# A change to a kernel

A Trainium2 kernel in raw Bass. Each change is traced through the code before it is run; then its result is given, and at the end why.

## The inputs

From the reference program:

~~~python
kernel_name = 'mk_audio_tower_d1_tok_audfeat512_r4_428c8b'
~~~

The reference program's inputs, by name, type and shape:

~~~text
x: float32 [16, 512, 128]
L0_tok_W0: float32 [128, 1024]
L0_tok_b0: float32 [128]
L0_tok_pos0: float32 [1, 127, 128]
L0_tok_W1: float32 [128, 2048]
L0_tok_b1: float32 [128]
L0_tok_pos1: float32 [1, 63, 128]
L0_tok_W2: float32 [128, 4096]
L0_tok_b2: float32 [128]
L0_tok_pos2: float32 [1, 31, 128]
L0_tok_scale_emb: float32 [3, 128]
L0_attn_w_qkv: float32 [384, 128]
L0_attn_w_agg: float32 [128, 128]
L0_attn_b_agg: float32 [128]
L0_ffn_expert_weights: float32 [1024, 2]
L0_ffn_expert_indices: int32 [1024, 2]
L0_ffn_w1: float32 [8, 128, 512]
L0_ffn_w2: float32 [8, 512, 128]
~~~

## The kernel

This version passes the check below. Parts that the changes do not touch are left out, as marked.

~~~python
from contextlib import ExitStack
import concourse.bass as bass
from concourse import mybir
F32 = mybir.dt.float32
F32R = mybir.dt.float32r
I32 = mybir.dt.int32
U32 = mybir.dt.uint32
ALU = mybir.AluOpType
ACT = mybir.ActivationFunctionType
AX_X = mybir.AxisListType.X
P = 128
BATCH, CTX = 16, 512
# ... lines 13 to 15 left out
N = sum(N_SCALE)
N0 = 104
N1 = N - N0
TILE_N = (N0, N1)
NE = N + 1
NB = -(-N // 32)
TAPS = sum(PATCHES)
# ... lines 23 to 28 left out
PHASES = 4
T_FFN, TOP_K, EXPERTS, FFN = 1024, 2, 8, 512
FC = FFN // P
N_TILES = T_FFN * TOP_K // P + EXPERTS - 1
FFN_B = -(-T_FFN // N)
FJ = 2 * FFN_B
COLS = FJ * TOP_K
def ffn_rows(b, t):
    return max(0, min(TILE_N[t], T_FFN - N * b - N0 * t))
FFN_TILES = [(b, t) for b in range(FFN_B) for t in range(2) if ffn_rows(b, t)]
def table(b, t):
# ... lines 40 to 46 stand in the diff
ROUND = max(ROUND_TILES)
TILES_BEFORE = [sum(ROUND_TILES[:n]) for n in range(ROUNDS + 1)]
assert TILES_BEFORE[-1] == N_TILES
WT_PARTS = ((0, 2), (2, 4), (4, 6), (6, 8), (8, 16), (16, 24), (24, 32), (32, 40), (40, 48), (48, 56))
X_SUBS = (2, 2)
X_PARTS = (tuple((0, 0, ph, ph + 1) for ph in range(PHASES))
           + tuple((g, sub, ph, ph + 2) for g, sub in ((0, 1), (1, 0), (1, 1)) for ph in (0, 2)))
def unit(scale, g, b0, nb):
    return scale, g, ((0, N_SCALE[scale], b0, nb),)
# ... lines 56 to 64 left out
LAST_ZEROS = (3, 3)
FIRSTS = (0, 1, 2, 0)
SECOND = (1, 2, 0, 1)
C_IDENT, C_TRI, C_ONES, C_IOTA = 0, P, 2 * P, 3 * P
C_THR = C_IOTA + COLS * EXPERTS
C_LT = C_THR + P
# ... lines 71 to 78 stand in the diff
    return c % PHASES * 2 + c // PHASES if scale == 0 else TAP_AT[scale] + c
def steps_of(u):
    scale, g, pieces = UNITS[u]
    if u == 0:
        return [(u, k, i, c) for ph in range(PHASES) for k in range(3) for c in (ph, ph + PHASES)
                for i in range(len(pieces))]
# ... lines 85 to 87 left out
def unit_ends():
    ends, at = {}, 0
    for c in sorted(PLAN):
        for half in range(2):
            much = sum(PLAN[c][3:] if half else PLAN[c][:3])
            for s in LEFT[at:at + much]:
                if s == steps_of(s[0])[-1]:
                    assert s is LEFT[at + much - 1], (c, half, s)
                    ends[(c, half)] = s[0]
            at += much
    assert at == len(LEFT), (at, len(LEFT))
# ... lines 99 to 103 left out
def x_parts_for(g, piece, taps):
    first, n, b0, nb = piece
    size = GROUP // X_SUBS[g]
    subs = range(b0 // size, (b0 + nb - 1) // size + 1)
# ... lines 108 to 110 left out
def build(nc, x0, x1, wt, pos, bias, wqkv, wagg, bagg, consts, ew, ei, w1, w2, z0, out):
    with ExitStack() as ctx:
        def sb(name, shape, dt=F32):
            return ctx.enter_context(nc.sbuf_tensor(name, shape, dt))
        def sem(name):
            return ctx.enter_context(nc.semaphore(name))
# ... lines 117 to 122 left out
        c_sb = sb("c_sb", [P, C_END])
# ... lines 124 to 141 left out
        probs = sb("probs", [P, 2, HALF, 2, NE])
        o_raw = sb("o_raw", [P, 2, NB, 32])
        warm = {ACT.Exp: sb("warm_exp", [P, 1]), ACT.Gelu: sb("warm_gelu", [P, 1])}
        o_tok = sb("o_tok", [P, 2, NB, 32])
        rden = sb("rden", [P, 2, NB])
        o_sb = sb("o_sb", [P, NB, 2, DH])
# ... lines 148 to 157 stand in the diff
        lt_t = sb("lt_t", [P, EXPERTS, EXPERTS])
        base_e = sb("base_e", [P, EXPERTS])
        end_e = sb("end_e", [P, EXPERTS])
        base_s = sb("base_s", [P, EXPERTS])
        slot_f = sb("slot_f", [P, COLS])
        slot_u = sb("slot_u", [P, COLS], U32)
        te_f = sb("te_f", [P, N_TILES])
        te_i = sb("te_i", [P, N_TILES], I32)
        zero = sb("zero", [P, P])
        zs0 = sb("zs0", [P, ROUND, ROW])
        slot_w = sb("slot_w", [P, N_TILES])
# ... lines 169 to 172 left out
        z2 = sb("z2", [P, 2, 2, TOP_K, ROW])
        with nc.sbuf_tensor("counts", [P, 2, COLS, EXPERTS], F32) as counts, \
                nc.sbuf_tensor("onehot", [P, COLS, EXPERTS], F32) as onehot, \
                nc.sbuf_tensor("ahead0", [P, 16 + COLS, EXPERTS], F32) as ahead0, \
                nc.sbuf_tensor("ahead1", [P, 16 + COLS, EXPERTS], F32) as ahead1, \
                nc.sbuf_tensor("rank", [P, COLS, EXPERTS], F32) as rank, \
                nc.sbuf_tensor("cmp_t", [P, EXPERTS, 16], F32) as cmp_t, \
                nc.sbuf_tensor("te_t", [P, N_TILES, EXPERTS], F32) as te_t:
            pass
        ahead = (ahead0, ahead1)
        h1k = sb("h1k", [P, FFN_B, 2, P])
# ... lines 184 to 199 left out
        x_raw, x_hi, x_lo = (x_raw0, x_raw1), (x_hi0, x_hi1), (x_lo0, x_lo1)
        w1_sb = sb("w1_sb", [P, EXPERTS, FFN])
        w2_sb = sb("w2_sb", [P, EXPERTS, FC, P])
        w1_now = sb("w1_now", [P, ROUND, FFN])
        w2_now = sb("w2_now", [P, ROUND, FC, P])
        hidT = sb("hidT", [P, ROUND, FC, P])
# ... lines 206 to 211 stand in the diff
        m_ps = ctx.enter_context(nc.psum_tensor("m_ps", [P, 3, 512], F32))
        e_ps = ctx.enter_context(nc.psum_tensor("e_ps", [P, 512], F32))
        last_probs = w1_sb[:].rearrange("p e f -> p (e f)")[:, 0:2 * HALF * 2 * NE].rearrange(
            "p (b t u n) -> p b t u n", b=2, t=HALF, u=2)
        def q_hi(b):
            return pair_a[:, b % 2, :, 0]
# ... lines 218 to 221 left out
        def k_b(b):
            return pair_b[:, b % 2, :, 0]
        def qk_ps():
            return m_ps[:, 0, 0:2 * N].rearrange("p (w n) -> p w n", w=2)
        def agg_bank(b):
            return e_ps[:, 2 * P:4 * P] if b == BATCH - 2 else m_ps[:, 0, 2 * P:4 * P]
# ... lines 228 to 234 stand in the diff
        idx_in, ew_in = sem("idx_in"), sem("ew_in")
        x_in = [sem(f"x_in{m}") for m in range(len(X_PARTS))]
        wt_in = [sem(f"wt_in{s}") for s in range(len(WT_PARTS))]
        w1_in, w2_in = sem("w1_in"), sem("w2_in")
        zero_set, z_cleared = sem("zero_set"), sem("z_cleared")
        pads_set, psum_set = sem("pads_set"), sem("psum_set")
        consts_r = sem("consts_r")
# ... lines 242 to 258 left out
        agg_done, h1_ready = sem("agg_done"), sem("h1_ready")
        stored = [sem(f"stored{i}") for i in range(2)]
# ... lines 261 to 264 left out
        eps2_added, rstd2_ready, z2_ready = sem("eps2_added"), sem("rstd2_ready"), sem("z2_ready")
        z2_twice, idx_ready, slot_w_ready = sem("z2_twice"), sem("idx_ready"), sem("slot_w_ready")
        scattered = [sem(f"scattered{i}") for i in range(2)]
        zs_turned, zsT_ready = sem("zs_turned"), sem("zsT_ready")
        zs_in = [sem(f"zs_in{i}") for i in range(2)]
        w1_ready, w2_ready, hid_done, hidT_ready = sem("w1_ready"), sem("w2_ready"), sem("hid_done"), sem("hidT_ready")
# ... lines 271 to 277 stand in the diff
            def load_wt(n):
                lo, hi = WT_PARTS[n]
                sp.dma_start(w_raw[:, lo:hi], wt[:, lo:hi]).then_inc(wt_in[n], 16)
            def load_x(m):
                g, sub, p0, p1 = X_PARTS[m]
                sp.dma_start(x_raw[g][:, sub, p0:p1], x_of[g][:, sub, p0:p1]).then_inc(x_in[m], 16)
# ... lines 284 to 291 left out
            sp.dma_start(comb[:], pos).then_inc(small_in, 16)
            sp.dma_start(bias_sb[:], bias).then_inc(small_in, 16)
            sp.dma_start(ei_sb[:], ei).then_inc(idx_in, 16)
            sp.dma_start(c_sb[:], consts).then_inc(consts_in, 16)
            sp.dma_start(wqkv_sb[:].rearrange("p w n -> p (w n)"), wqkv.rearrange("p w n -> p (w n)")).then_inc(wqkv_in, 16)
            sp.dma_start(bagg_sb[:], bagg).then_inc(agg_in, 16)
            sp.dma_start(wagg_sb[:], wagg).then_inc(agg_in, 16)
# ... lines 299 to 302 left out
            sp.dma_start(ew_sb[:], ew).then_inc(ew_in, 16)
            sp.dma_start(z_dram, z0).then_inc(z_cleared, 16)
            def load_experts(lo, hi):
                sp.wait_ge(tok_done, units_for(GROUP - 1))
                sp.dma_start(w1_sb[:, lo:hi], w1[lo:hi].rearrange("e h f -> h e f")).then_inc(w1_in, 16)
                sp.dma_start(w2_sb[:, lo:hi], w2[lo:hi].rearrange("e (c p) d -> p e c d", p=P)).then_inc(w2_in, 16)
            def place(b, pair, odd, u, parts):
                half = HALF * DH
                to, of = pair[odd:P:2, b % 2, u], qk[half * u:half * (u + 1), parts]
                sp.dma_start(to.bitcast(F32), of.bitcast(F32)).then_inc(qk_placed[b % 2], 16)
            def place_qk(b):
                sp.wait_ge(qk_hi_ready, b + 1)
                if b < 2:
                    sp.wait_ge(units_set, 2)
                else:
                    sp.wait_ge(s2_done, 2 * b - 2)
                for u in range(2):
                    place(b, pair_a, 0, u, slice(0, 2))
                sp.wait_ge(qk_lo_ready, b + 1)
                for u in range(2):
                    place(b, pair_a, 1, u, slice(0, 4, 3))
# ... lines 324 to 333 stand in the diff
                if b == BATCH - 1:
                    return
                sp.dma_start(out[b][N0:N, :], h1[0:N1, b % 2, 1, :]).then_inc(stored[b % 2], 16)
            def load_zs(n):
                if n == 1:
                    sp.wait_ge(tok_done, len(UNITS))
                elif n >= 2:
                    sp.wait_ge(zs_turned, n - 1)
                    sp.wait_ge(idx_ready, n - 1)
                    sp.wait_ge(slot_w_ready, n - 1)
                sp.dma_start(zs[n % 2][:, 0:ROUND_TILES[n], :],
                             z_dram[TILES_BEFORE[n] * P:TILES_BEFORE[n + 1] * P, :].rearrange("(i p) d -> p i d", p=P)
                             ).then_inc(zs_in[n % 2], 16)
            for c in range(-1, BATCH + 1):
# ... lines 348 to 350 left out
                if 1 <= c <= EXPERTS // 2:
                    load_experts(2 * c - 2, 2 * c)
                if n == -1:
                    for i in range(2):
                        sp.wait_ge(scattered[i], 16 * TOP_K * len([b for b, t in FFN_TILES if b % 2 == i]))
                    load_zs(0)
# ... lines 357 to 371 stand in the diff
            g = nc.gpsimd
            g.memset(zero[:], 0.0).then_inc(zero_set, 1)
            g.memset(eps_t[:], EPS)
            g.memset(mhalf_t[:], -0.5)
            g.memset(qk[:, :, N:NE].bitcast(F32), 0.0)
            g.memset(q_max[:, :, N:NE].bitcast(F32), 0.0)
# ... lines 378 to 384 left out
            def stage1(b):
# ... lines 386 to 388 left out
                g.tensor_tensor(var_eps[:], mv[:, :, 1], eps_t[:], ALU.add).then_inc(eps_added, 1)
                pool.wait_ge(eps_added, b + 1)
                g.tensor_tensor(rstd[:], var_eps[:], mhalf_t[:], ALU.pow).then_inc(rstd_ready, 1)
            def keep_h(b):
                pool.wait_ge(z_ready, b * 2 + 2)
                if b > 3:
                    pool.wait_ge(h1_ready, b - 3)
                g.tensor_tensor(hb[:, b % 4], h_sb[:], bagg_sb[:].unsqueeze(1).to_broadcast([P, 2, P]),
                                ALU.add).then_inc(hb_ready, 1)
            def ffn_rstd(b):
                pool.wait_ge(mv2_ready, 2 * b + 2)
                g.tensor_tensor(var_eps2[:], mv2[:, :, 1], eps_t[:], ALU.add).then_inc(eps2_added, 1)
                pool.wait_ge(eps2_added, b + 1)
                g.tensor_tensor(rstd2[:], var_eps2[:], mhalf_t[:], ALU.pow).then_inc(rstd2_ready, 1)
            def two_rows(b):
                pool.wait_ge(z2_ready, 2 * b + 2)
# ... lines 405 to 414 stand in the diff
                pool.wait_ge(z2_twice, 3 * b + 3)
            def scatter(b, t, k):
                n, col = ffn_rows(b, t), table(b, t) * TOP_K + k
                g.indirect_dma_start(
                    z_dram, bass.IndirectOffsetOnAxis(ap=slot_u[0:n, col:col + 1], axis=0),
                    z2[0:n, b % 2, t, k, :], None).then_inc(scattered[b % 2], 16)
            def lo_x(m):
# ... lines 422 to 424 left out
                g.tensor_tensor(x_lo[g_][:, sub, p0:p1], x_raw[g_][:, sub, p0:p1],
                                x_hi[g_][:, sub, p0:p1].bitcast(F32), ALU.subtract).then_inc(x_lo_ready, 1)
# ... lines 427 to 430 left out
            def scatter_y(n, i):
                if not (0 <= n < ROUNDS and i < ROUND_TILES[n]):
                    return
                if n == ROUNDS - 1:
                    pool.wait_ge(y_last, i + 1)
                else:
# ... lines 437 to 452 stand in the diff
                for i in range(lo, min(hi, ROUND_TILES[n])):
                    e = pool.value_load(te_i[0:1, TILES_BEFORE[n] + i:TILES_BEFORE[n] + i + 1],
                                        min_val=0, max_val=EXPERTS - 1)
                    if n:
                        pool.wait_ge(hid_done, TILES_BEFORE[n - 1] + i + 1)
                    g.tensor_copy(w1_now[:, i, :],
                                  w1_sb[:, bass.ds(e, 1), :].rearrange("p a f -> p (a f)")).then_inc(w1_ready, 1)
            def fetch_w2(n):
                if not 0 <= n < ROUNDS:
                    return
                for i in range(ROUND_TILES[n]):
                    e = pool.value_load(te_i[0:1, TILES_BEFORE[n] + i:TILES_BEFORE[n] + i + 1],
# ... lines 465 to 467 left out
                    g.tensor_copy(w2_now[:, i].rearrange("p c d -> p (c d)"),
                                  w2_sb[:, bass.ds(e, 1), :, :].rearrange("p a c d -> p (a c d)")).then_inc(w2_ready, 1)
            for c in range(-2, BATCH):
# ... lines 471 to 476 left out
                if 0 <= b - 1 < FFN_B - 1:
# ... lines 478 to 482 left out
                if 0 <= b < FFN_B:
# ... lines 484 to 490 left out
                    if b == FFN_B - 1:
# ... lines 492 to 502 left out
                if b == FFN_B - 1:
# ... lines 504 to 512 left out
                    second_scores(c, 1)
                scatter_y(n - 1, 2)
                if n >= 0 and c + 2 < BATCH:
                    keep_h(c + 2)
                if 0 <= b < FFN_B - 1:
                    second_scores(c, 1)
# ... lines 519 to 524 stand in the diff
            def h_copy(b):
                act.wait_ge(h_turned, b + 1)
                if b:
                    act.wait_ge(hb_ready, b)
                    act.wait_ge(z_ready, 2 * b)
                s.copy(h_sb[:], m_ps[:, 1, 0:2 * P].rearrange("p (t d) -> p t d", t=2)).then_inc(h_ready, 1)
# ... lines 531 to 546 left out
            def exps(b, blk):
                n = TILE_N[blk]
# ... lines 549 to 562 left out
            def weigh_y(n):
# ... lines 564 to 566 left out
                if n >= 2:
                    act.wait_ge(y_out[n % 2], 16 * sum(ROUND_TILES[n % 2:n:2]))
                act.wait_ge(slot_w_ready, n + 1)
                for i in range(ROUND_TILES[n]):
                    at = TILES_BEFORE[n] + i
                    s.activation(y_sb[:, n % 2, i, :], e_ps[:, i * P:(i + 1) * P], ACT.Copy,
                                 scale=slot_w[:, at:at + 1]).then_inc(y_ready, 1)
            def last_y(i):
                n, at = ROUNDS - 1, TILES_BEFORE[ROUNDS - 1] + i
                act.wait_ge(y_done, ROUNDS)
                if i == 0:
                    act.wait_ge(y_out[n % 2], 16 * sum(ROUND_TILES[n % 2:n:2]))
                    act.wait_ge(slot_w_ready, n + 1)
                s.activation(y_sb[:, n % 2, i, :], e_ps[:, i * P:(i + 1) * P], ACT.Copy,
                             scale=slot_w[:, at:at + 1]).then_inc(y_last, 1)
            def last_exps(b):
                act.wait_ge(w1_ready, N_TILES)
                for i, (banks, f, blk) in enumerate(zip(SECOND, (0, 0, 1, 1), (0, 1, 0, 1))):
                    n = TILE_N[blk]
# ... lines 586 to 590 left out
            def gelu(n, i):
                if not (0 <= n < ROUNDS and i < ROUND_TILES[n]):
                    return
                act.wait_ge(hid_done, TILES_BEFORE[n] + i + 1)
                s.activation(hidT[:, i].rearrange("p c s -> p (c s)"), e_ps[:] if i % 2 else m_ps[:, 1, :],
                             ACT.Gelu).then_inc(hidT_ready, 1)
            def first_zsT_copy():
                act.wait_ge(zs_turned, 1)
                m = ROUND_TILES[0]
                s.copy(zsT[:, 0:m, :].rearrange("p i s -> p (i s)"), e_ps[:, 0:m * P]).then_inc(zsT_ready, 1)
            def load_table(func):
                s.activation(warm[func][:], c_sb[:, C_ONES:C_ONES + 1], func)
# ... lines 603 to 610 left out
            def counts_copy():
                act.wait_ge(counted, 2)
                s.copy(counts[:].rearrange("p a c e -> p (a c e)"),
                       s_ps[:, 3, 0:2 * COLS * EXPERTS]).then_inc(counts_ready, 1)
# ... lines 615 to 630 left out
            for c in range(-2, BATCH):
# ... lines 632 to 658 left out
                elif 0 <= c + 1 < BATCH:
# ... lines 660 to 678 left out
            act.wait_ge(h1_ready, BATCH + 1)
            s.dma_start(out[BATCH - 1][N0:N, :], h1[0:N1, (BATCH - 1) % 2, 1, :]).then_inc(stored[(BATCH - 1) % 2], 16)
        @block.vector
        def _(dve):
            v = nc.vector
            v.memset(m_ps[:], 0.0).then_inc(psum_set, 1)
            def hT_evac(u):
# ... lines 686 to 688 left out
                at = 0
                for i, (first, n, b0, nb) in enumerate(pieces):
# ... lines 691 to 693 left out
                    ps = bank[:, at:at + n * nb].rearrange("p (s n b) -> p s b n", s=subs, n=n)
                    at += n * nb
                    ins = v.tensor_tensor(
                        hT[:, g, b0:b0 + nb, a:a + n].rearrange("p (s b) n -> p s b n", s=subs), ps,
                        comb[:, a:a + n].unsqueeze(1).unsqueeze(1).to_broadcast([P, subs, nb // subs, n]),
                        ALU.add)
                ins.then_inc(hT_ready, 1)
            def lo_w(n):
                lo, hi = WT_PARTS[n]
                dve.wait_ge(w_hi_ready, n + 1)
                v.tensor_tensor(w_lo[:, lo:hi], w_raw[:, lo:hi], w_hi[:, lo:hi].bitcast(F32),
                                ALU.subtract).then_inc(w_lo_ready, 1)
            def lo_x(m):
                g, sub, p0, p1 = X_PARTS[m]
                dve.wait_ge(x_hi_ready, m + 1)
                v.tensor_tensor(x_lo[g][:, sub, p0:p1], x_raw[g][:, sub, p0:p1],
                                x_hi[g][:, sub, p0:p1].bitcast(F32), ALU.subtract).then_inc(x_lo_ready, 1)
            steps = [0]
            def link(ins):
                steps[0] += 1
                ins.then_inc(route, 1)
                dve.wait_ge(route, steps[0])
            def prepare_consts():
                dve.wait_ge(consts_in, 16)
                v.tensor_copy(ident_r[:], ident).then_inc(consts_r, 1)
            def prepare_comb():
                dve.wait_ge(small_in, 32)
                for i in range(3):
                    cs = comb[:, N_AT[i]:N_AT[i] + N_SCALE[i]]
                    v.tensor_scalar(cs, cs, bias_sb[:, i:i + 1], bias_sb[:, 3 + i:4 + i], ALU.add,
                                    ALU.add).then_inc(comb_ready, 1)
# ... lines 725 to 727 left out
            def route_onehot():
                dve.wait_ge(idx_in, 16)
                link(v.tensor_copy(ei_f[:], ei_sb[:].rearrange("p j k -> p (j k)")))
                v.tensor_tensor(onehot[:], ei_f[:].unsqueeze(2).to_broadcast([P, COLS, EXPERTS]),
                                c_sb[:, C_IOTA:C_IOTA + COLS * EXPERTS].rearrange("p (c e) -> p c e", e=EXPERTS),
                                ALU.is_equal).then_inc(onehot_ready, 1)
            def route_ahead():
                dve.wait_ge(counts_ready, 1)
                link(v.tensor_copy(ahead[0][:, 16:], counts[:, 0]))
                at = 0
                for d in (1, 2, 4, 8, 16):
                    link(v.tensor_tensor(ahead[1 - at][:, 16:], ahead[at][:, 16:],
                                         ahead[at][:, 16 - d:16 + COLS - d], ALU.add))
                    at = 1 - at
            def route_tiles():
                total = ahead[1][:, 15 + COLS, :]
                link(v.tensor_tensor(cmp_t[:], total.unsqueeze(2).to_broadcast([P, EXPERTS, 16]),
                                     c_sb[:, C_THR:C_THR + P].rearrange("p (e m) -> p e m", m=16), ALU.is_gt))
                link(v.tensor_reduce(tiles_e[:], cmp_t[:], AX_X, ALU.add))
                link(v.tensor_tensor(lt_t[:], tiles_e[:].unsqueeze(1).to_broadcast([P, EXPERTS, EXPERTS]),
                                     c_sb[:, C_LT:C_LT + 64].rearrange("p (e f) -> p e f", f=EXPERTS), ALU.mult))
                link(v.tensor_reduce(base_e[:], lt_t[:], AX_X, ALU.add))
# ... lines 750 to 766 stand in the diff
                v.tensor_tensor(te_t[:], end_e[:].unsqueeze(1).to_broadcast([P, N_TILES, EXPERTS]),
                                c_sb[:, C_TILE:C_TILE + N_TILES * EXPERTS].rearrange("p (i e) -> p i e", e=EXPERTS),
                                ALU.is_le)
                link(v.tensor_tensor(rank[:], rank[:], onehot[:], ALU.mult))
                v.tensor_reduce(te_f[:], te_t[:], AX_X, ALU.add)
                link(v.tensor_reduce(slot_f[:], rank[:], AX_X, ALU.add))
# ... lines 773 to 785 left out
            def ln_z(b):
                dve.wait_ge(rstd_ready, b + 1)
                for t in range(2):
                    v.tensor_scalar(z_sb[:, t, :], h_sb[:, t, :], mv[:, t, 0:1], rstd[:, t:t + 1],
                                    ALU.subtract, ALU.mult).then_inc(z_ready, 1)
            def set_units():
                dve.wait_ge(pads_set, 1)
                for u in range(2):
                    v.tensor_copy(pair_b[:, :, u, 0, 0:N],
                                  c_sb[:, C_SEL + P * u:C_SEL + P * u + 1].unsqueeze(1).to_broadcast([P, 2, N])
                                  ).then_inc(units_set, 1)
            def qk_low(b):
# ... lines 798 to 800 left out
                v.tensor_tensor(qk[:, 2:4, 0:N], qk_ps(), qk[:, 0:2, 0:N].bitcast(F32),
                                ALU.subtract).then_inc(qk_lo_ready, 1)
# ... lines 803 to 808 left out
            def maxima(b, blk):
                n = TILE_N[blk]
                dve.wait_ge(s1_done, 2 * b + blk + 1)
                for f in range(2):
                    src = s_ps[0:n, 2 * f:2 * f + 2, 0:2 * NE].rearrange("p t (u n) -> p t u n", u=2)[:, :, :, 0:N]
                    v.tensor_reduce(nmax[0:n, blk, 2 * f:2 * f + 2, MAX_ROW[0]:MAX_ROW[1] + 1:2], src, AX_X, ALU.max,
                                    negate=True).then_inc(max_ready, 1)
            def last_maxima(b):
                for i, (banks, f, blk) in enumerate(zip(FIRSTS, (0, 0, 1, 1), (0, 1, 0, 1))):
                    n = TILE_N[blk]
                    dve.wait_ge(s1_done, 2 * b + i + 1)
                    src = pair_of(banks)[0:n, :, 0:2 * NE].rearrange("p t (u n) -> p t u n", u=2)[:, :, :, 0:N]
                    v.tensor_reduce(nmax[0:n, blk, 2 * f:2 * f + 2, MAX_ROW[0]:MAX_ROW[1] + 1:2], src, AX_X, ALU.max,
                                    negate=True).then_inc(max_ready, 1)
            def take_max(b):
                dve.wait_ge(max_placed, b + 1)
                dve.wait_ge(qk_placed[b % 2], 16 * PLACES * (b // 2 + 1))
                v.tensor_tensor(q_max[:, :, 0:N], q_lo(b)[:, :, 0:N].bitcast(F32),
                                m_ps[:, 2, 0:N].unsqueeze(1).to_broadcast([P, 2, N]), ALU.add).then_inc(max_in, 1)
# ... lines 828 to 834 left out
            def norm(b):
# ... lines 836 to 838 left out
                v.tensor_tensor(o_sb[:].rearrange("p j r d -> p r j d"), o_tok[:, :, :, 0:DH],
                                rden[:].unsqueeze(3).to_broadcast([P, 2, NB, DH]), ALU.mult).then_inc(o_ready, 1)
# ... lines 841 to 844 left out
            def residual(b):
                dve.wait_ge(agg_done, b + 1)
                dve.wait_ge(hb_ready, b + 1)
                if b < FFN_B:
                    dst = h1k[:, b]
                else:
                    dst = h1[:, b % 2]
                    if b - 2 >= FFN_B:
                        dve.wait_ge(stored[b % 2], 32 * ((b - FFN_B) // 2))
                if b < BATCH - 2:
                    dve.wait_ge(v_done, b + 3)
                v.tensor_tensor(dst, agg_bank(b).rearrange("p (t d) -> p t d", t=2), hb[:, b % 4], ALU.add).then_inc(h1_ready, 1)
            def last_pads(b):
# ... lines 858 to 863 stand in the diff
                    v.transpose(o_tok[:, r].rearrange("p j i -> p (j i)"), m_ps[:, r, 0:32 * NB]).then_inc(o_tok_ready, 1)
                    dve.wait_ge(o_tok_ready, b + 1 + r)
                    v.reciprocal(rden[:, r], o_tok[:, r, :, DH]).then_inc(rden_ready, 1)
                    dve.wait_ge(rden_ready, b + 1 + r)
                    v.tensor_tensor(o_sb[:, :, r, :], o_tok[:, r, :, 0:DH],
                                    rden[:, r].unsqueeze(2).to_broadcast([P, NB, DH]), ALU.mult).then_inc(o_ready, 1)
# ... lines 870 to 872 left out
            def last_residual(b):
                dve.wait_ge(stored[b % 2], 32 * ((b - FFN_B) // 2))
                for t in range(2):
                    n = TILE_N[t]
                    dve.wait_ge(agg_done, b + 1 + t)
                    v.tensor_tensor(h1[0:n, b % 2, t, :], s_ps[0:n, t, 0:P], hb[0:n, b % 4, t, :],
                                    ALU.add).then_inc(h1_ready, 1)
            def ffn_stats(b):
                dve.wait_ge(h1_ready, b + 1)
                for t in range(2):
                    v.bn_stats(stats2[:, t, :], h1k[:, b, t, :]).then_inc(stats2_ready, 1)
# ... lines 884 to 886 left out
            def ffn_z(b):
                dve.wait_ge(rstd2_ready, b + 1)
                if b >= 2:
                    dve.wait_ge(scattered[b % 2], 16 * TOP_K * 2 * (b // 2))
                for t in range(2):
                    v.tensor_scalar(z2[:, b % 2, t, 0, 0:P], h1k[:, b, t, :], mv2[:, t, 0:1], rstd2[:, t:t + 1],
                                    ALU.subtract, ALU.mult).then_inc(z2_ready, 1)
            def zsT_evac(n):
                if not 0 <= n < ROUNDS:
                    return
                m = ROUND_TILES[n]
                dve.wait_ge(zs_turned, n + 1)
# ... lines 899 to 906 stand in the diff
            lo_w(4)
            lo_w(5)
            lo_x(4)
            lo_x(5)
            for n in range(6, len(WT_PARTS)):
                lo_w(n)
# ... lines 913 to 921 left out
            for c in range(-2, BATCH + 1):
# ... lines 923 to 927 left out
                elif 0 <= c < BATCH:
                    maxima(c, 0)
                if c == 0:
                    v_copy(0)
                if 0 <= c - 2 < FFN_B:
                    ffn_z(c - 2)
                if 0 < n < ROUNDS:
                    turn(c - 1)
# ... lines 936 to 941 stand in the diff
                    continue
                if c == BATCH - 1:
                    nmaxT_copy(c)
                elif c >= -1:
                    qk_low(c + 1)
# ... lines 947 to 956 left out
                if c == BATCH - 1:
                    last_pads(c)
                if c - 1 >= 0:
                    norm(c - 1)
                if n >= 0 and c + 2 < BATCH:
# ... lines 962 to 969 stand in the diff
                    ln_z(c + 2)
# ... lines 971 to 977 stand in the diff
                    residual(c - 1)
                if c + 2 < BATCH and n > 0:
                    ln_z(c + 2)
                if 0 <= c - 1 < FFN_B:
                    ffn_stats(c - 1)
        @block.tensor
        def _(pe):
            def tok(u, k, i, c):
# ... lines 986 to 991 left out
                first, n, b0, nb = pieces[i]
                st, t = PATCHES[scale] // 2, tap_at(scale, c)
                size = GROUP // X_SUBS[g]
                s0, subs = b0 // size, max(1, nb // size)
# ... lines 996 to 998 left out
                at = sum(piece_cols(p) for p in pieces[:i])
                bank = s_ps[:, u] if u <= FIRST else e_ps
                ms = slice(m0, m0 + (n - 1) * step + 1, step)
                if subs == 1:
                    dst = bank[:, at:at + n * nb].rearrange("p (n b) -> p n b", n=n)
                    src = x_part[:, s0, c % PHASES, ms, :]
                else:
                    dst = bank[:, at:at + n * nb].rearrange("p (s n b) -> p s n b", s=subs, n=n)
                    src = x_part[:, s0:s0 + subs, c % PHASES, ms, :]
                at_piece = [s for s in steps_of(u) if u == 0 or s[2] == i]
                mm = pe.matmul(dst, w_part[:, t, :], src,
# ... lines 1010 to 1012 left out
            def tok_waits(u, k, i, c):
                scale, g, pieces = UNITS[u]
                taps = (c,) if u == 0 else range(PATCHES[scale])
                if k == 0:
                    if u == FIRST:
                        pe.wait_ge(counts_ready, 1)
                    elif i == 0 and u > FIRST + 1:
                        pe.wait_ge(hT_ready, u)
                    pe.wait_ge(x_hi_ready, x_parts_for(g, pieces[i], taps))
                elif k == 1:
# ... lines 1023 to 1035 left out
            def h_turn(b):
# ... lines 1037 to 1040 left out
                if 0 <= n < ROUNDS:
                    pe.wait_ge(hidT_ready, TILES_BEFORE[n] + (ROUND_TILES[n] - 1) // 2 * 2 + 1)
                h = hT[:, b // GROUP, b % GROUP]
                pe.transpose(m_ps[0:N0, 1, 0:P], h[:, 0:N0], ident)
                pe.transpose(m_ps[0:N1, 1, P:2 * P], h[:, N0:N], ident).then_inc(h_turned, 1)
            def z_turn(b):
                pe.wait_ge(z_ready, b * 2 + 2)
                pe.transpose(m_ps[:, 2, 0:N0], z_sb[0:N0, 0, :], ident[0:N0, 0:N0])
                pe.transpose(m_ps[:, 2, N0:N], z_sb[0:N1, 1, :], ident[0:N1, 0:N1]).then_inc(z_turned, 1)
            def project_qk(b):
# ... lines 1051 to 1053 left out
                elif b == 1:
# ... lines 1055 to 1058 left out
            def project_v(b):
                pe.wait_ge(qk_lo_ready, b + 1)
                pe.matmul(m_ps[0:N0, 0, 0:P], zT[:, 0:N0], wqkv_sb[:, 2, :], start=True, stop=True)
                pe.matmul(m_ps[0:N1, 0, P:2 * P], zT[:, N0:N], wqkv_sb[:, 2, :], start=True,
                          stop=True).then_inc(v_done, 1)
            def four(dst, a, b, blk, u, start, stop, heads=range(HALF)):
                n = TILE_N[blk]
                for i, t in enumerate(heads):
                    rs = slice(32 * t, 32 * t + 32)
                    mm = pe.matmul(dst[0:n, i, u * NE:(u + 1) * NE], a[rs, u, N0 * blk:N0 * blk + n],
# ... lines 1069 to 1083 left out
            def s1_pair(b, i):
# ... lines 1085 to 1088 left out
                elif i == 1:
                    pe.wait_ge(probs_ready, 4 * b)
                elif i == 2:
                    pe.wait_ge(h1_ready, b - 1)
                    pe.wait_ge(hidT_ready, N_TILES - 1)
# ... lines 1094 to 1100 left out
            def place_pair(b, f):
                pe.wait_ge(max_ready, 4 * b + 2 + 2 * f)
                if f == 0:
                    pe.wait_ge(y_last, ROUND_TILES[-1])
                for blk in range(2):
                    n = TILE_N[blk]
                    w = N0 if blk == 0 else NE - N0
                    mm = pe.matmul(e_ps[64 * f:64 * f + 64, N0 * blk:N0 * blk + w],
# ... lines 1109 to 1121 left out
            def s2_pair_maxima(b, i):
                f, blk = divmod(i, 2)
                n, dst = TILE_N[blk], pair_of(SECOND[i])
# ... lines 1125 to 1128 left out
                pe.wait_ge(consts_r, 2)
                for u in range(2):
                    for t in range(2):
                        rs = slice(32 * (2 * f + t), 32 * (2 * f + t) + 32)
                        mm = pe.matmul(dst[0:n, t, u * NE:(u + 1) * NE], sel_r[rs, u, 0:n], nmaxT[rs, :],
                                       start=False, stop=(u == 1))
                mm.then_inc(s2_done, 1)
            def place_max(b):
                pe.wait_ge(max_ready, b * 4 + 4)
                pe.wait_ge(zT_ready, b + 2)
                for blk in range(2):
                    n = TILE_N[blk]
                    w = N0 if blk == 0 else NE - N0
                    mm = pe.matmul(m_ps[:, 2, N0 * blk:N0 * blk + w], nmax[0:n, blk].rearrange("p t r -> p (t r)"),
# ... lines 1143 to 1155 left out
            def pv(b, rs=range(2)):
                pe.wait_ge(probs_ready, b * 4 + 4)
                pe.wait_ge(v_ready, b + 2)
                if b:
                    pe.wait_ge(h1_ready, b)
                for r in rs:
                    for blk in range(2):
                        n = TILE_N[blk]
# ... lines 1164 to 1169 left out
            def last_pv(b, blk):
# ... lines 1171 to 1174 left out
                n = TILE_N[blk]
# ... lines 1176 to 1181 left out
            def aggregate(b):
# ... lines 1183 to 1189 left out
                pe.matmul(bank[0:N0, 0:P], o_T[:, 0:N0], wagg_sb[:], start=True, stop=True)
                pe.matmul(bank[0:N1, P:2 * P], o_T[:, N0:N], wagg_sb[:], start=True, stop=True).then_inc(agg_done, 1)
            def last_aggregate(b):
                pe.wait_ge(oT_ready, b + 1)
                pe.wait_ge(probs_ready, 4 * b + 4)
                pe.matmul(s_ps[0:N0, 0, 0:P], o_T[:, 0:N0], wagg_sb[:], start=True, stop=True).then_inc(agg_done, 1)
                pe.matmul(s_ps[0:N1, 1, 0:P], o_T[:, N0:N], wagg_sb[:], start=True, stop=True).then_inc(agg_done, 1)
            def zs_turn(n):
# ... lines 1198 to 1200 left out
                if n:
                    pe.wait_ge(hidT_ready, TILES_BEFORE[n - 1] + 2)
# ... lines 1203 to 1205 left out
                for i in range(ROUND_TILES[n]):
                    mm = pe.transpose(e_ps[:, i * P:(i + 1) * P], zs[n % 2][:, i, 0:P], ident)
                mm.then_inc(zs_turned, 1)
            def hidden(n, i):
                if not (0 <= n < ROUNDS and i < ROUND_TILES[n]):
                    return
                pe.wait_ge(zsT_ready, n + 1)
                pe.wait_ge(w1_ready, TILES_BEFORE[n] + i + 1)
                if i == 0:
                    pe.wait_ge(h_ready, min(E0 + n + 2, BATCH))
                elif i == 1:
                    if n:
                        pe.wait_ge(y_ready, TILES_BEFORE[n])
                else:
                    pe.wait_ge(hidT_ready, TILES_BEFORE[n] + i - 1)
# ... lines 1221 to 1224 left out
            def down(n, lo, hi):
                if not 0 <= n < ROUNDS:
                    return
                for i in range(lo, min(hi, ROUND_TILES[n])):
                    pe.wait_ge(w2_ready, TILES_BEFORE[n] + i + 1)
                    if i == 0:
                        pe.wait_ge(hidT_ready, TILES_BEFORE[n + 1])
# ... lines 1232 to 1236 left out
                    if i == ROUND_TILES[n] - 1:
# ... lines 1238 to 1241 left out
            for u in range(FIRST):
                for s in steps_of(u):
                    if s[3] == 0 or u == 0:
                        tok_waits(*s)
                        if u == 2 and s[1:3] == (2, 0):
                            pe.wait_ge(consts_in, 16)
                            pe.wait_ge(onehot_ready, 1)
                            oh, cols = onehot[:].rearrange("p c e -> p (c e)"), COLS * EXPERTS
                            for i, at in enumerate((C_ONES, C_TRI)):
                                pe.matmul(s_ps[:, 3, i * cols:(i + 1) * cols], c_sb[:, at:at + P], oh,
                                          start=True, stop=True).then_inc(counted, 1)
                    tok(*s)
            pe.wait_ge(consts_r, 1)
# ... lines 1255 to 1333 left out
def constants(np):
    c = np.zeros((P, C_END), np.float32)
    c[:, C_IDENT:C_IDENT + P] = np.eye(P)
    c[:, C_TRI:C_TRI + P] = np.triu(np.ones((P, P)), 1)
    c[:, C_ONES:C_ONES + P] = 1.0
    c[:, C_IOTA:C_IOTA + COLS * EXPERTS] = np.tile(np.arange(EXPERTS), COLS)
    c[:, C_THR:C_THR + P] = np.tile(np.arange(16) * P, EXPERTS)
    c[:, C_LT:C_LT + 64] = np.tril(np.ones((EXPERTS, EXPERTS)), -1).reshape(-1)
    c[:, C_TILE:C_TILE + N_TILES * EXPERTS] = np.repeat(np.arange(N_TILES), EXPERTS)
# ... lines 1343 to 1350 stand in the diff
    return c
def by_table(np, a, rest):
    out = np.full((P, FJ, TOP_K), rest, a.dtype)
    for b, t in FFN_TILES:
        n, at = ffn_rows(b, t), N * b + N0 * t
        out[0:n, table(b, t)] = a[at:at + n]
# ... lines 1357 to 1363 stand in the diff
    import concourse.bacc as bacc
    from concourse.bass_utils import run_bass_kernel_spmd
    a = {k: np.asarray(v) for k, v in inputs.items()}
    xt = a["x"].transpose(2, 0, 1).reshape(P, GROUPS, GROUP, CTX)
    arrays = {
        **{f"x{g}": xt[:, g].reshape(P, X_SUBS[g], GROUP // X_SUBS[g], CTX // PHASES, PHASES).transpose(0, 1, 4, 3, 2)
           for g in range(GROUPS)},
        "wt": np.concatenate([a[f"L0_tok_W{i}"].reshape(P, p, P).transpose(2, 1, 0)
                              [:, sorted(range(p), key=lambda c, i=i: tap_at(i, c))]
                              for i, p in enumerate(PATCHES)], axis=1),
        "pos": np.concatenate([a[f"L0_tok_pos{i}"][0] for i in range(3)], axis=0).T,
        "bias": np.stack([a[f"L0_tok_b{i}"] for i in range(3)]
                         + [a["L0_tok_scale_emb"][i] for i in range(3)], axis=1),
        "wqkv": a["L0_attn_w_qkv"].T.reshape(P, 3, P),
        "wagg": a["L0_attn_w_agg"].T.reshape(2, HALF, DH, P).transpose(1, 0, 2, 3).reshape(P, P),
        "bagg": np.broadcast_to(a["L0_attn_b_agg"][None, :], (P, P)),
        "consts": constants(np),
        "ew": by_table(np, a["L0_ffn_expert_weights"], 0),
        "ei": by_table(np, a["L0_ffn_expert_indices"], EXPERTS),
        "w1": a["L0_ffn_w1"],
        "w2": a["L0_ffn_w2"],
        "z0": free_slots(np),
    }
    arrays = {k: np.ascontiguousarray(v) for k, v in arrays.items()}
    nc = bacc.Bacc("TRN2", target_bir_lowering=False, num_devices=1)
    aps = [nc.dram_tensor(k, v.shape, mybir.dt.from_np(v.dtype), kind="ExternalInput").ap() for k, v in arrays.items()]
    out = nc.dram_tensor("out", (BATCH, N, P), F32, kind="ExternalOutput").ap()
# ... lines 1391 to 1393 left out
~~~

## The check

Each version is built for the chip and then run in the instruction-level simulator with its race detector on. The run must end, and the outputs must be finite and agree with the reference within bounds. A version can fail by a data race, a semaphore race, a deadlock, NaN or inf, wrong values, a read of memory that it has not written, or a refusal by the build. The simulator fills memory that was never written with NaN and refuses most reads of bytes that still belong to an earlier tile.

## Change 1, to the kernel above

~~~diff
--- before.py
+++ after.py
@@ -40,7 +40,6 @@
     return FFN_B * t + b
 ROW = 132
 ID, WEIGHT = P, P + 1
-NO_TOKEN = 4096.0
 E0 = 7
 ROUND_TILES = (3, 3, 3, 3, 3, 3, 3, 2)
 ROUNDS = len(ROUND_TILES)
@@ -71,8 +70,7 @@
 C_TILE = C_LT + 64
 C_IDS = C_TILE + N_TILES * EXPERTS
 C_SEL = C_IDS + COLS
-C_FREE = C_SEL + 2 * P
-C_END = C_FREE + 1
+C_END = C_SEL + 2 * P
 def piece_cols(piece):
     return piece[1] * piece[3]
 def tap_at(scale, c):
@@ -148,10 +146,6 @@
         o_T = sb("o_T", [P, NB * 32])
         ew_sb = sb("ew_sb", [P, FJ, TOP_K])
         idx_u = sb("idx_u", [P, N_TILES], U32)
-        ids_t = sb("ids_t", [P, FJ, TOP_K])
-        same = sb("same", [P, FJ])
-        same_id = sb("same_id", [P, FJ])
-        same_w = sb("same_w", [P, FJ])
         ei_sb = sb("ei_sb", [P, FJ, TOP_K], I32)
         ei_f = sb("ei_f", [P, COLS])
         tiles_e = sb("tiles_e", [P, EXPERTS])
@@ -206,6 +200,7 @@
         zsT = sb("zsT", [P, ROUND, P])
         y_sb = sb("y_sb", [P, 2, ROUND, P])
         zs = (zs0, sb("zs1", [P, ROUND, ROW]))
+        y_back = sb("y_back", [P, FFN_B, 2, TOP_K, P])
         nmaxT = sb("nmaxT", [P, NE], F32R)
         sel_r = sb("sel_r", [P, 2, P], F32R)
         s_ps = ctx.enter_context(nc.psum_tensor("s_ps", [P, 4, 512], F32))
@@ -228,7 +223,7 @@
         def pair_of(banks):
             return m_ps[:, 1:3] if banks == 2 else s_ps[:, 2 * banks:2 * banks + 2]
         z_dram = nc.dram_tensor("z_slots", (N_TILES * P, ROW), F32, kind="Internal").ap()
-        rows = out.rearrange("b n d -> (b n) d")
+        y_dram = nc.dram_tensor("y_rows", (T_FFN * TOP_K + N_TILES * P, P), F32, kind="Internal").ap()
         ident = c_sb[:, C_IDENT:C_IDENT + P]
         consts_in, small_in = sem("consts_in"), sem("small_in")
         wqkv_in, agg_in = sem("wqkv_in"), sem("agg_in")
@@ -271,7 +266,9 @@
         y_done, y_ready = sem("y_done"), sem("y_ready")
         y_last = sem("y_last")
         y_out = [sem(f"y_out{i}") for i in range(2)]
-        first_stored, pairs_ready = sem("first_stored"), sem("pairs_ready")
+        y_back_in = [sem(f"y_back_in{i}") for i in range(2)]
+        y_summed = [sem(f"y_summed{i}") for i in range(2)]
+        first_stored = sem("first_stored")
         block = ctx.enter_context(nc.Block())
         @block.sync
         def _(sp):
@@ -324,10 +321,21 @@
                 if b:
                     for u in range(2):
                         place(b, pair_b, 0, u, slice(1, 3))
-            def store_h1k(b):
-                sp.wait_ge(h1_ready, b + 1)
-                sp.dma_start(out[b][0:N0, :], h1k[0:N0, b, 0, :]).then_inc(first_stored, 16)
-                sp.dma_start(out[b][N0:N, :], h1k[0:N1, b, 1, :]).then_inc(first_stored, 16)
+            def load_y(t):
+                whole = FFN_B if t == 0 else FFN_B - 1
+                n = TILE_N[t]
+                src = y_dram[0:N * TOP_K * whole, :].rearrange("(b n k) d -> n b k d", b=whole, k=TOP_K)
+                sp.dma_start(y_back[0:n, 0:whole, t], src[N0 * t:N0 * t + n]).then_inc(y_back_in[t], 16)
+            def load_last_y():
+                at, n = TOP_K * (N * (FFN_B - 1) + N0), ffn_rows(FFN_B - 1, 1)
+                sp.dma_start(y_back[0:n, FFN_B - 1, 1],
+                             y_dram[at:at + TOP_K * n, :].rearrange("(n k) d -> n k d", k=TOP_K)
+                             ).then_inc(y_back_in[1], 16)
+            def store_h1k(t):
+                n = TILE_N[t]
+                sp.wait_ge(y_summed[t], 2 if t == 0 else 4)
+                sp.dma_start(out[0:FFN_B, N0 * t:N0 * t + n, :].rearrange("b n d -> n b d"),
+                             h1k[0:n, :, t, :]).then_inc(first_stored, 16)
             def store_h1(b):
                 sp.wait_ge(h1_ready, b + 1)
                 sp.dma_start(out[b][0:N0, :], h1[0:N0, b % 2, 0, :]).then_inc(stored[b % 2], 16)
@@ -357,15 +365,20 @@
                     load_zs(1)
                 if 0 <= n < ROUNDS - 2:
                     load_zs(n + 2)
-                if 0 < c <= FFN_B:
-                    store_h1k(c - 1)
                 if FFN_B < c < BATCH - 1:
                     store_h1(c - 1)
                 elif c == BATCH:
+                    for i in range(2):
+                        sp.wait_ge(y_out[i], 16 * sum(ROUND_TILES[i::2]))
+                    load_y(0)
+                    load_y(1)
+                    load_last_y()
+                    store_h1k(0)
+                    store_h1k(1)
                     store_h1(c - 2)
                     store_h1(c - 1)
+            sp.wait_ge(first_stored, 32)
             for i in range(2):
-                sp.wait_ge(y_out[i], 16 * sum(ROUND_TILES[i::2]))
                 sp.wait_ge(stored[i], 32 * len([b for b in range(FFN_B, BATCH) if b % 2 == i]))
         @block.gpsimd
         def _(pool):
@@ -405,10 +418,10 @@
                 if b == 0:
                     pool.wait_ge(routed, 1)
                     pool.wait_ge(z_cleared, 16)
-                    pool.wait_ge(pairs_ready, 1)
+                    pool.wait_ge(ew_in, 16)
                 z = z2[:, b % 2]
                 g.tensor_copy(z[:, :, 1, 0:P], z[:, :, 0, 0:P]).then_inc(z2_twice, 1)
-                ids = ids_t[:].rearrange("p (t b) k -> p t b k", t=2)
+                ids = c_sb[:, C_IDS:C_IDS + COLS].rearrange("p (t b k) -> p t b k", t=2, k=TOP_K)
                 g.tensor_copy(z[:, :, :, ID], ids[:, :, b, :]).then_inc(z2_twice, 1)
                 weights = ew_sb[:].rearrange("p (t b) k -> p t b k", t=2)
                 g.tensor_copy(z[:, :, :, WEIGHT], weights[:, :, b, :]).then_inc(z2_twice, 1)
@@ -437,16 +450,15 @@
                     pool.wait_ge(y_ready, TILES_BEFORE[n] + i + 1)
                 if i == 0:
                     pool.wait_ge(idx_ready, n + 1)
-                if i:
-                    pool.wait_ge(y_out[n % 2], 16 * (sum(ROUND_TILES[n % 2:n:2]) + i))
-                elif n:
-                    pool.wait_ge(y_out[(n - 1) % 2], 16 * sum(ROUND_TILES[(n - 1) % 2:n:2]))
-                else:
-                    pool.wait_ge(first_stored, 32 * FFN_B)
-                    pool.wait_ge(stored[FFN_B % 2], 32)
                 at = TILES_BEFORE[n] + i
-                g.indirect_dma_start(rows, bass.IndirectOffsetOnAxis(ap=idx_u[:, at:at + 1], axis=0),
-                                     y_sb[:, n % 2, i, :], None, compute_op=ALU.add).then_inc(y_out[n % 2], 16)
+                g.indirect_dma_start(y_dram, bass.IndirectOffsetOnAxis(ap=idx_u[:, at:at + 1], axis=0),
+                                     y_sb[:, n % 2, i, :], None).then_inc(y_out[n % 2], 16)
+            def add_y(t, n, b0, b1):
+                y = y_back[0:n, b0:b1, t]
+                g.tensor_tensor(y[:, :, 0], y[:, :, 0], y[:, :, 1], ALU.add).then_inc(y_summed[t], 1)
+                pool.wait_ge(y_summed[t], 1 + 2 * (b0 > 0))
+                g.tensor_tensor(h1k[0:n, b0:b1, t], h1k[0:n, b0:b1, t], y[:, :, 0], ALU.add).then_inc(y_summed[t], 1)
+                pool.wait_ge(y_summed[t], 2 + 2 * (b0 > 0))
             def fetch_w1(n, lo, hi):
                 if not 0 <= n < ROUNDS:
                     return
@@ -519,6 +531,9 @@
                     scatter(b, 1, 0)
                 if 0 <= c - 1 < FFN_B:
                     ffn_rstd(c - 1)
+            pool.wait_ge(y_back_in[1], 32)
+            add_y(1, N1, 0, FFN_B - 1)
+            add_y(1, ffn_rows(FFN_B - 1, 1), FFN_B - 1, FFN_B)
         @block.scalar
         def _(act):
             s = nc.scalar
@@ -750,17 +765,6 @@
             def route_ends():
                 link(v.tensor_tensor(end_e[:], base_e[:], tiles_e[:], ALU.add))
                 link(v.tensor_scalar(base_s[:], base_e[:], float(P), None, ALU.mult))
-            def route_pairs():
-                dve.wait_ge(ew_in, 16)
-                ids = c_sb[:, C_IDS:C_IDS + COLS].rearrange("p (j k) -> p j k", k=TOP_K)
-                e = ei_f[:].rearrange("p (j k) -> p j k", k=TOP_K)
-                v.tensor_copy(ids_t[:], ids)
-                link(v.tensor_tensor(same[:], e[:, :, 0], e[:, :, 1], ALU.is_equal))
-                v.tensor_scalar(same_id[:], same[:], NO_TOKEN, None, ALU.mult)
-                link(v.tensor_tensor(same_w[:], same[:], ew_sb[:, :, 1], ALU.mult))
-                v.tensor_tensor(ew_sb[:, :, 0], ew_sb[:, :, 0], same_w[:], ALU.add)
-                link(v.tensor_tensor(ew_sb[:, :, 1], ew_sb[:, :, 1], same_w[:], ALU.subtract))
-                v.tensor_tensor(ids_t[:, :, 1], ids_t[:, :, 1], same_id[:], ALU.add).then_inc(pairs_ready, 1)
             def route_slots():
                 link(v.tensor_tensor(rank[:], ahead[1][:, 15:15 + COLS, :], counts[:, 1], ALU.add))
                 link(v.tensor_tensor(rank[:], rank[:], base_s[:].unsqueeze(1).to_broadcast([P, COLS, EXPERTS]), ALU.add))
@@ -858,6 +862,12 @@
                 dve.wait_ge(o_raw_ready, b)
                 dve.wait_ge(probs_ready, 4 * b + 2)
                 v.memset(m_ps[:, 0:2, N:32 * NB], 1.0).then_inc(pads_set, 1)
+            def add_first_y():
+                dve.wait_ge(y_back_in[0], 16)
+                y = y_back[0:N0, :, 0]
+                v.tensor_tensor(y[:, :, 0], y[:, :, 0], y[:, :, 1], ALU.add).then_inc(y_summed[0], 1)
+                dve.wait_ge(y_summed[0], 1)
+                v.tensor_tensor(h1k[0:N0, :, 0], h1k[0:N0, :, 0], y[:, :, 0], ALU.add).then_inc(y_summed[0], 1)
             def last_norm(b):
                 for r in range(2):
                     dve.wait_ge(pv_done, b + 1 + r)
@@ -899,8 +909,7 @@
                 if n:
                     v.tensor_copy(zsT[:, 0:m, :].rearrange("p i s -> p (i s)"), e_ps[:, 0:m * P]).then_inc(zsT_ready, 1)
                 v.tensor_copy(slot_w[:, TILES_BEFORE[n]:TILES_BEFORE[n + 1]], zs[n % 2][:, 0:m, WEIGHT]).then_inc(slot_w_ready, 1)
-                v.tensor_scalar(idx_u[:, TILES_BEFORE[n]:TILES_BEFORE[n + 1]], zs[n % 2][:, 0:m, ID], c_sb[:, C_FREE:C_FREE + 1], None,
-                                ALU.min).then_inc(idx_ready, 1)
+                v.tensor_copy(idx_u[:, TILES_BEFORE[n]:TILES_BEFORE[n + 1]], zs[n % 2][:, 0:m, ID]).then_inc(idx_ready, 1)
             for m in range(PHASES):
                 lo_x(m)
                 lo_w(m)
@@ -936,6 +945,7 @@
                 if 0 <= c < BATCH - 1:
                     maxima(c, 1)
                 if c == BATCH:
+                    add_first_y()
                     last_norm(c - 1)
                     residual(c - 2)
                     last_residual(c - 1)
@@ -962,8 +972,6 @@
                     late_h_copy(c + 2)
                 if c + 2 < BATCH:
                     ln_stats(c + 2)
-                if c == -2:
-                    route_pairs()
                 if c == 0:
                     route_slots()
                 if c + 2 < BATCH and n <= 0:
@@ -971,7 +979,7 @@
                 if c == -2:
                     route_ends()
                 if n == 2:
-                    v.tensor_copy(sel_r[:].rearrange("p u n -> p (u n)"), c_sb[:, C_SEL:C_FREE]).then_inc(consts_r, 1)
+                    v.tensor_copy(sel_r[:].rearrange("p u n -> p (u n)"), c_sb[:, C_SEL:C_END]).then_inc(consts_r, 1)
                 if 0 < c + 1 < BATCH:
                     v_copy(c + 1)
                 if 0 <= c - 1 < BATCH - 2:
@@ -1343,8 +1351,7 @@
     for b, t in FFN_TILES:
         token = N * b + N0 * t + np.arange(P)
         for k in range(TOP_K):
-            c[:, C_IDS + table(b, t) * TOP_K + k] = token
-    c[:, C_FREE] = FFN_B * N + np.arange(P)
+            c[:, C_IDS + table(b, t) * TOP_K + k] = TOP_K * token + k
     for t in range(HALF):
         for u in range(2):
             c[32 * t + MAX_ROW[u], C_SEL + P * u:C_SEL + P * (u + 1)] = 1.0
@@ -1357,7 +1364,7 @@
     return out
 def free_slots(np):
     rows = np.zeros((N_TILES * P, ROW), np.float32)
-    rows[:, ID] = NO_TOKEN
+    rows[:, ID] = T_FFN * TOP_K + np.arange(N_TILES * P)
     return rows
 def kernel(**inputs):
     import numpy as np
~~~

### Trace

1. Hunks in order.
   - `NO_TOKEN` and `C_FREE` go, and `C_END` shrinks by one column.
   - `ids_t`, `same`, `same_id` and `same_w` go (200 bytes a partition).
   - `y_back` [P, FFN_B, 2, TOP_K, P] is added after `zs1`, before `nmaxT` and `sel_r`.
   - The `rows` view of `out` is replaced by `y_dram`, T_FFN*TOP_K + N_TILES*P rows.
   - `pairs_ready` goes; `y_back_in[2]` and `y_summed[2]` come.
   - SP: `load_y`, `load_last_y`, a new `store_h1k(t)`, moved to `c == BATCH`; the final waits change.
   - Pool: `two_rows` waits on `ew_in` and reads ids from `c_sb`; `scatter_y` loses its serial waits and the accumulate; `add_y` is new.
   - DVE: `route_pairs` goes, `add_first_y` comes, `idx_u` is a plain copy, `sel_r` is read up to `C_END`.
   - Host: ids become `TOP_K * token + k`; free slots get unique ids.

2. Sizes. `N_SCALE` is left out. Patches of 8, 16 and 32 sum to the 56 taps of `WT_PARTS`, and the step `PATCHES[scale] // 2` on 512 samples gives 127 + 63 + 31 = 221. So N = 221, N1 = 117, FFN_B = 5, FJ = 10, COLS = 20, N_TILES = 23. `ffn_rows(4,0)` = min(104, 140) = 104 and `ffn_rows(4,1)` = min(117, 36) = 36.

3. Scatter rows. Can two slots name one row, or a row past the end? Real ids are 2*token + k with token < 1024, so 0 to 2047, each once. Free ids are 2048 + slot, slot 0 to 2943, so at most 4991. `y_dram` has 2048 + 2944 = 4992 rows, so all are inside. A token routed twice to one expert has two columns, hence two ranks, two slots and two rows. The Trainium skill's DMA page demands unique destination indices within one DMA, and that holds without `route_pairs`. All values are exact in fp32 when copied to U32.

4. Are unordered scatters now a DRAM race? With the old `wait_ge(y_out...)` gone, several are in flight. They write disjoint rows and no longer read the destination, so the skill's warning on accumulating DMAs does not apply. Their sources are separate `y_sb` slices.

5. Could `y_sb` be overwritten while a scatter reads it? `weigh_y(2)` waits `y_out[0]` >= 48. Round 0 supplies exactly 48, and round 2's scatters need `y_ready` written after that wait, so no later increment can stand in. Round 6 waits 16*9 = 144 for rounds 0, 2, 4. `last_y(0)` waits `y_out[1]` >= 16*(3+3+3) = 144, and round 7's scatters wait on `y_last`, after it. Full totals are 192 and 176; SP waits for both. No semaphore ambiguity.

6. `two_rows` operands. The layout `(t b k)` matches `table(b, t) = FFN_B * t + b` times TOP_K plus k; `ids[:, :, b, :]` is [P,2,2], as is `z[:, :, :, ID]`. Who orders Pool after the constants' load? Pool waits `routed`, whose increment is in a left-out line. The DVE routing chain follows `dve.wait_ge(consts_in, 16)` and itself reads `c_sb`, so routing's completion carries that order. `ew_sb` is covered by `pool.wait_ge(ew_in, 16)`, and DVE no longer writes it.

7. Removal of `route_pairs` from DVE: does anything lose a link? `route_ends` reads `base_e` and `tiles_e`, both produced through `link` in `route_tiles`. `steps[0]` is counted dynamically, so values stay consistent. No printed wait on `pairs_ready` remains.

8. `load_y(0)`: rows 0:2210 viewed with b=5, n=221, k=2; rows n 0:104 give [104,5,2,128], equal to `y_back[0:104, 0:5, 0]`. Highest token is 884+103 = 987, written. `load_y(1)`: rows 0:1768, n 104:221, b=4, shape [117,4,2,128]. `load_last_y`: at = 2*(884+104) = 1976, 72 rows, ending at 2048, shape [36,2,128]. Every row read belongs to a routed token. SP issues all three after both full `y_out` waits, so the DRAM read follows landed writes.

9. Sums. DVE waits `y_back_in[0]` >= 16, the only DMA on it; its first add makes `y_summed[0]` 1, it waits, the second makes 2. Pool waits `y_back_in[1]` >= 32, both DMAs in full. `add_y(1,117,0,4)`: 1, wait 1, 2, wait 2. `add_y(1,36,4,5)`: 3, wait 3, 4, wait 4. Store waits of 2 and 4 match. Operands are SBUF, all starting at partition 0, so legal for Pool and free of the quadrant hazard on DVE. Rows 36 to 116 of batch 4, t=1 keep plain h1, which is right for tokens >= 1024.

10. Is `h1k` ordered for Pool? The last DVE write of the t=1 half that Pool touches, `residual(4)`, precedes `ffn_stats` and `ffn_z`, whose rows pass through `scattered`, `zs_in`, `y_ready`, `y_out` and `y_back_in`. The DVE reads in `ffn_z` precede `z2_ready` in the same chain. No later printed name takes the bytes of `h1k`.

11. Deadlock? DVE blocks at `c == BATCH` in `add_first_y` until the last scatter lands. That needs `y_last` = 2. PE's `place_pair(b, 0)` itself waits on `y_last`, and `place_pair(b, 1)` behind it places the maxima that DVE consumes in `nmaxT_copy(15)` at c = 15. So `y_last` does not depend on DVE's c = 16 work. Pool's loop ends at c = 15 and scatters there on `y_last`. SP's printed stores before that point stop at `store_h1(13)`, c = 14. `store_h1(14)` comes after the loads, so there is no cycle. `last_residual(15)` needs `stored[1]` >= 160 from b = 5, 7, 9, 11, 13, all issued earlier.

12. Stores. `out[0:5, 0:104]` and `out[0:5, 104:221]` as n b d match [104,5,128] and [117,5,128]. `first_stored` gets 16 twice; SP waits 32. They are disjoint from `store_h1` rows, and no other write touches those rows now.

13. Placement. `y_back` costs 5*2*2*128*4 = 10240 bytes and pushes `nmaxT` and `sel_r` along. The total cannot be formed: the big x and w allocations are left out. The late buffers apparently reuse x storage, since `load_experts` waits `tok_done` first. Could shifted `sel_r` land on x bytes still read? It is written at n == 2, while `load_zs` for n == 1 already waits `tok_done` >= len(UNITS), and DVE evacuates the units itself. `nmaxT` is filled at c = 15 and `y_back` later still. The late list through `sel_r` is about 69.5 KB, and growth probably sits under the peak of the big x and w allocations; this is the unproved part.

14. `sel_r` copy: `C_SEL:C_END` is now 2*P = 256 columns, as before. The host no longer writes `C_FREE`, and `DramTensor` shapes follow `C_END`. Free slots have weight 0 and zero rows, giving finite zeros.

15. Weighing: no fault found. The riskiest new access is the read of `y_dram` by `load_y`, closed by `sp.wait_ge(y_out[i], 16 * sum(ROUND_TILES[i::2]))` with distinct rows. Remaining risk lies in unseen space and aliasing. The forecast is a pass.

Verdict before the run: it passes the check (chance of passing: 88 in 100).

### Result

The version passed the check. It also gave the right result on a Trainium2 chip.

## Why change 1 passed

A near version failed with a data race:

~~~text
RaceCondition: Single-core race (core 0)
WRITE(y_rows) without proper synchronization with prior op WRITE(y_rows) that updates y_out0 to 48, but this WRITE only waited on y_out0 >= 0. Both are SDMA packets (numbered per (queue, engine) ring, over the whole run, in the order their producers registered them): prior is packet #22 on SWDGE queue 0 (qPoolDynamic) engine 10; current is packet #24 on SWDGE queue 0 (qPoolDynamic) engine 10: same ring (engine 10), but no packet from #22 up to (not including) #24 carries DMB or WB, and a bit on the later packet itself orders nothing before it. Remedy: DMB or WB on the earlier packet (or one be [cut]
[cut]
~~~

From that version to this one (the hunks that bear on the fault; 3 others are left out):

~~~diff
--- before.py
+++ after.py
@@ -226,5 +224,5 @@
             return m_ps[:, 1:3] if banks == 2 else s_ps[:, 2 * banks:2 * banks + 2]
         z_dram = nc.dram_tensor("z_slots", (N_TILES * P, ROW), F32, kind="Internal").ap()
-        y_dram = nc.dram_tensor("y_rows", (N * FFN_B * TOP_K, P), F32, kind="Internal").ap()
+        y_dram = nc.dram_tensor("y_rows", (T_FFN * TOP_K + N_TILES * P, P), F32, kind="Internal").ap()
         ident = c_sb[:, C_IDENT:C_IDENT + P]
         consts_in, small_in = sem("consts_in"), sem("small_in")
@@ -912,6 +910,5 @@
                     v.tensor_copy(zsT[:, 0:m, :].rearrange("p i s -> p (i s)"), e_ps[:, 0:m * P]).then_inc(zsT_ready, 1)
                 v.tensor_copy(slot_w[:, TILES_BEFORE[n]:TILES_BEFORE[n + 1]], zs[n % 2][:, 0:m, WEIGHT]).then_inc(slot_w_ready, 1)
-                v.tensor_scalar(idx_u[:, TILES_BEFORE[n]:TILES_BEFORE[n + 1]], zs[n % 2][:, 0:m, ID], c_sb[:, C_FREE:C_FREE + 1], None,
-                                ALU.min).then_inc(idx_ready, 1)
+                v.tensor_copy(idx_u[:, TILES_BEFORE[n]:TILES_BEFORE[n + 1]], zs[n % 2][:, 0:m, ID]).then_inc(idx_ready, 1)
             for m in range(PHASES):
                 lo_x(m)
@@ -1356,5 +1353,4 @@
         for k in range(TOP_K):
             c[:, C_IDS + table(b, t) * TOP_K + k] = TOP_K * token + k
-    c[:, C_FREE] = T_FFN * TOP_K + np.arange(P)
     for t in range(HALF):
         for u in range(2):
@@ -1369,5 +1365,5 @@
 def free_slots(np):
     rows = np.zeros((N_TILES * P, ROW), np.float32)
-    rows[:, ID] = NO_TOKEN
+    rows[:, ID] = T_FFN * TOP_K + np.arange(N_TILES * P)
     return rows
 def kernel(**inputs):
~~~

The easiest place to break was `scatter_y`. Its indirect writes to `y_dram` no longer wait for each other, so several can be in flight from Pool. The Trainium skill's DMA page says that the writes of two DMAs are not ordered even on one engine's ring, and that the ordering a kernel author has is the completion semaphore. Unordered writes are therefore safe only if their rows are disjoint.

Real slots use 0 to 2047, once each. Free slots get `T_FFN * TOP_K + np.arange(N_TILES * P)`, 2048 to 4991, inside the 4992 rows of `y_dram`. The plain `tensor_copy` keeps those ids.

The near version clipped every free slot with `ALU.min` against `T_FFN * TOP_K + np.arange(P)`. Free slots in the same partition of different tiles then shared a row from 2048 to 2175. The message reports just that: a WRITE(y_rows) after the one that takes `y_out0` to 48, the third scatter of round 0, with no wait between. The later write is likely a scatter of the next round; the message does not name the tile.

In the old kernel the `y_out` wait before each scatter after the first protected the shared free rows. The loads are safe separately, behind SP's full `y_out` waits of 192 and 176.

The trace in hindsight. The forecast was right. Steps 3 and 4 decided it: ids distinct over all tiles, 4992 rows, hence unordered scatters that cannot collide. Recounted and correct: 48, 144, 192 and 176 in step 5; 987, 1976 and 2048 in step 8; 160 in step 11; 10240 bytes and about 69.5 KB in step 13. The result settles step 13's open doubt about space and aliasing, on the simulator and by the correct run on the chip. Step 6 rested on a left-out `routed` increment, step 11 partly on the left-out body of `nmaxT_copy`, and step 13 on a guess about buffer reuse.

To carry over. When waits between indirect scatters are removed, check that destination rows are distinct across all scatters in flight, padding slots included, and not only within one DMA.
